# Two-layer cross-attention with windowed masked softmax and per-channel normalisation

A Trainium2 kernel in raw Bass, and a series of changes to it. Each change is traced through the code, then its result is given.

The kernel handles 16 batches of 128 channels by 1024 positions, software-pipelined: while the eight pairs of 64-wide windows of batch b run, the pieces named in `FRONT` prepare batch b+1 and `tail` finishes batch b-1. The tensor engine does the projections, the scores and the output sums. The scalar engine does the exponentials and most evictions, the vector engine does maxima, masks and normalisation, the Pool engine spreads the maxima and adds the residual, and the sync engine moves data. Two `misc` PSUM banks alternate among all projection uses, and `use` computes the turn number of each, which `take`, `put` and `evicted` turn into semaphore waits. `past` turns a per-batch count into a wait for most of the other semaphores, so all cross-engine order is explicit.

## The inputs

The reference program's inputs, by name, type and shape:

~~~text
x: float32 [16, 128, 1024]
ctx_4096: float32 [16, 128, 1024]
mask_Bx1x4096_ff1: float32 [16, 1, 1024]
L0_xattn_wq_rgb: float32 [128, 128]
L0_xattn_wk_rgb: float32 [128, 128]
L0_xattn_wv_rgb: float32 [128, 128]
L0_xattn_wq_point: float32 [128, 128]
L0_xattn_wk_point: float32 [128, 128]
L0_xattn_wv_point: float32 [128, 128]
L0_xattn_proj_r2p: float32 [128, 128]
L0_xattn_proj_p2r: float32 [128, 128]
L1_xattn_W_in: float32 [384, 128]
L1_xattn_b_in: float32 [384]
L1_xattn_W_out: float32 [128, 128]
L1_xattn_b_out: float32 [128]
~~~

## The kernel

This version passes the check below.

~~~python
from contextlib import ExitStack
import concourse.bass as bass
from concourse import mybir
B, C, T, H = 16, 128, 1024, 8
D = C // H
CH = 64
PR = 2 * CH
NP = T // PR
HALF = T // 2
SCALE = float(D) ** -0.5
NEG = -1.0e9
PTS = 2
OFF = -1.0e30
EPS = 1e-5
F32 = mybir.dt.float32
BF16 = mybir.dt.bfloat16
ALU = mybir.AluOpType
ACT = mybir.ActivationFunctionType
AX_X = mybir.AxisListType.X
TAIL = ["wo0", "wo1"]
FRONT = ["M", "A", "k0", "S", "k1", "V0", "QA", "V1", "PM", "y0", "y1", "q0", "q1"]
PLACE = {0: ["M"], 1: ["A", "k0"], 2: ["S", "k1"], 3: ["V0", "QA"], 4: ["V1", "PM"],
         5: ["y0", "y1"], 6: ["q0", "q1"], 7: []}
USES = len(TAIL) + len(FRONT)
def program(nc, x, g, xT, gT, mask, mask_ck, w_l0, w_v, w_qkv, wo, b_col, b_v, consts,
            indicator, out):
    with ExitStack() as ctx:
        def sb(name, shape, dt=F32):
            return ctx.enter_context(nc.sbuf_tensor(name, shape, dt))
        def ps(name):
            return ctx.enter_context(nc.psum_tensor(name, [C, HALF], F32))
        def sem(name):
            return ctx.enter_context(nc.semaphore(name))
        X = sb("X", [C, 2, T])
        G = sb("G", [C, 2, T])
        XT = sb("XT", [C, T])
        GT = sb("GT", [C, T])
        mrow = sb("mrow", [2, NP, CH])
        WL0 = sb("WL0", [C, 6, C])
        WV = sb("WV", [C, 2, C])
        WQKV = sb("WQKV", [C, 3, C])
        WOZ = sb("WOZ", [C, 4, C])
        bcol = sb("bcol", [C, 4])
        bv = sb("bv", [C, C])
        ident = sb("ident", [C, C])
        onesbd = sb("onesbd", [C, 2, D])
        offb = sb("offb", [C, C])
        i2b = sb("i2b", [C, CH], BF16)
        indb = sb("indb", [2, C], BF16)
        nb = sb("nb", [C, B * NP])
        halfneg = sb("halfneg", [C, 1])
        epsc = sb("epsc", [C, 1])
        carrier = sb("carrier", [C, 1])
        Msb = sb("Msb", [C, C])
        Asb = sb("Asb", [C, 2, C])
        Ssb = sb("Ssb", [C, 2, C])
        nmx0 = sb("nmx0", [C, 2])
        E0 = sb("E0", [C, 2, C])
        sum0 = sb("sum0", [C, 2])
        rs0 = sb("rs0", [C, 2])
        ET = sb("ET", [C, 2, C])
        QAsb = sb("QAsb", [C, 2, C])
        WY = sb("WY", [C, 2, C])
        Y = sb("Y", [C, 2, T])
        qs = sb("qs", [C, T])
        qb = sb("qb", [C, 2, T], BF16)
        ks = sb("ks", [C, 2, T])
        kb = sb("kb", [C, T], BF16)
        Qz0, Qz1 = sb("Qz0", [C, H, T]), sb("Qz1", [C, H, T])
        Kz0, Kz1 = sb("Kz0", [C, H, T], BF16), sb("Kz1", [C, H, T], BF16)
        Qz, Kz = [Qz0, Qz1], [Kz0, Kz1]
        Vz = sb("Vz", [C, 2, NP, H, 2, D])
        mbias = sb("mbias", [2, 2, NP, CH], BF16)
        nmx = sb("nmx", [C, 2, H], BF16)
        mex = sb("mex", [C, 2, H, CH], BF16)
        bones = sb("bones", [C, 2, CH], BF16)
        PT = sb("PT", [C, PTS, HALF])
        rden = sb("rden", [C, HALF])
        On = sb("On", [C, 2, NP, 2, CH])
        R = sb("R", [C, T])
        maskb = sb("maskb", [C, T])
        stats = sb("stats", [C, 2, 6])
        mv = sb("mv", [C, 2])
        ve = sb("ve", [C, 1])
        rstd = sb("rstd", [C, 1])
        misc = [ps("misc0"), ps("misc1")]
        MX = [ps("mx0"), ps("mx1")]
        SC = [ps("sc0"), ps("sc1")]
        PVb, DN = ps("pv"), ps("dn")
        consts_in = sem("consts_in")
        setup = sem("setup")
        setup_pool = sem("setup_pool")
        setup_act = sem("setup_act")
        zeroed_pool, zeroed_dve = sem("zeroed_pool"), sem("zeroed_dve")
        maskb_in = sem("maskb_in")
        turned_in = sem("turned_in")
        loaded = [sem("loaded0"), sem("loaded1")]
        misc_ready = [sem("misc_ready0"), sem("misc_ready1")]
        misc_out = [sem("misc_out0"), sem("misc_out1")]
        l0_max, l0_exp, l0_turned = sem("l0_max"), sem("l0_exp"), sem("l0_turned")
        cast_k, cast_q = sem("cast_k"), sem("cast_q")
        q_spread = [sem("q_spread0"), sem("q_spread1")]
        k_spread = [sem("k_spread0"), sem("k_spread1")]
        mbias_ready = sem("mbias_ready")
        mx_ready, mx_taken, m_ready = sem("mx_ready"), sem("mx_taken"), sem("m_ready")
        sc_ready, exp_done = sem("sc_ready"), sem("exp_done")
        pv_done = sem("pv_done")
        rden_done, norm_done = sem("rden_done"), sem("norm_done")
        added = sem("added")
        stats_done, aggr_done, ve_done, rstd_done = sem("stats_done"), sem("aggr_done"), sem("ve_done"), sem("rstd_done")
        normed = sem("normed")
        stored = sem("stored")
        NCONST = 11 + 16
        class At:
            def __init__(self, i, par):
                self.i, self.par = i, par
            def b(self, shift=0):
                return self.i * 2 + (self.par + shift)
            def first(self, shift=0):
                return isinstance(self.i, int) and self.b(shift) < 0
        def past(eng, s, at, per, shift, extra):
            if isinstance(at.i, int) and per * at.b(shift) + extra <= 0:
                return
            eng.wait_ge(s, at.i * (2 * per) + (per * (at.par + shift) + extra))
        def use(at, name):
            if at is None:
                n = FRONT.index(name)
                return n % 2, n // 2, 0
            n = USES * (at.par + 1) - 4 + (TAIL + FRONT).index(name)
            if at is LAST:
                n -= len(FRONT)
            return n % 2, n // 2, at.i * USES
        def wait_use(eng, sems, at, name, back):
            bank, turn, base = use(at, name)
            if isinstance(base, int) and base + turn + back <= 0:
                return
            eng.wait_ge(sems[bank], base + (turn + back))
        def take(eng, at, name):
            wait_use(eng, misc_ready, at, name, 1)
            return misc[use(at, name)[0]]
        def put(eng, at, name):
            wait_use(eng, misc_out, at, name, 0)
            return misc[use(at, name)[0]]
        def evicted(eng, at, name):
            wait_use(eng, misc_out, at, name, 1)
        def out_sem(at, name):
            return misc_out[use(at, name)[0]]
        def ready_sem(at, name):
            return misc_ready[use(at, name)[0]]
        START = At(-1, 1)
        def fr(at):
            return None if at is START else at
        def nxt(at):
            return (at.par + 1) % 2
        def batches(eng, body):
            body(START)
            body(At(0, 0))
            body(At(0, 1))
            with eng.Fori(1, B // 2 - 1) as i:
                body(At(i, 0))
                body(At(i, 1))
            body(At(B // 2 - 1, 0))
            body(At(B // 2 - 1, 1))
            body(None)
        def has_front(at):
            return at is START or not (isinstance(at.i, int) and at.b() == B - 1)
        def following(at):
            return At(at.i, 1) if at.par == 0 else At(at.i + 1, 0)
        LAST = At(B // 2, 0)
        def wait_spread(eng, sems, at, shift=0):
            par = (at.par + shift) % 2
            turn = (at.par + shift - par) // 2
            eng.wait_ge(sems[par], at.i * (16 * H) + 16 * H * (turn + 1))
        def wait_loaded(eng, at, shift):
            par = (at.par + shift) % 2
            turn = (at.par + shift - par) // 2
            eng.wait_ge(loaded[par], at.i * 32 + 32 * (turn + 1))
        block = ctx.enter_context(nc.Block())
        @block.sync
        def _(sp):
            def load(par, b):
                for dst, src in ((G, g), (X, x)):
                    sp.dma_start(dst[:, par, :], src[b]).then_inc(loaded[par], 16)
            def load_turned(b):
                for dst, src in ((XT, xT), (GT, gT)):
                    sp.dma_start(dst[:], src[b].rearrange("(p t) c -> p (t c)", t=T // C)).then_inc(turned_in, 16)
                sp.dma_start(mrow[:], mask[b].rearrange("o (p c k) -> (o c) p k", c=2, k=CH)).then_inc(turned_in, 16)
            def load_mask(b):
                sp.dma_start(maskb[:], mask[b].to_broadcast([C, T])).then_inc(maskb_in, 16)
            sp.dma_start(WL0[:], w_l0.rearrange("p (a c) -> p a c", c=C)).then_inc(consts_in, 16)
            load_turned(0)
            load(0, 0)
            for dst, src in ((WV, w_v.rearrange("p (a c) -> p a c", c=C)), (WQKV, w_qkv.rearrange("p (a c) -> p a c", c=C)),
                             (bcol[:, 0:3], b_col), (ident, consts[:, 0:C]),
                             (onesbd, consts[:, C:C + 2 * D].rearrange("p (c d) -> p c d", c=2)),
                             (Asb[:, 0, 0:CH], consts[:, 160:160 + CH]), (offb, consts[:, 224:224 + C]),
                             (nb, mask_ck), (Msb[0:2, :], indicator)):
                sp.dma_start(dst if dst.__class__ is bass.AP else dst[:], src).then_inc(consts_in, 16)
            sp.dma_start(bv[:], b_v.to_broadcast([C, C])).then_inc(consts_in, 16)
            sp.wait_ge(setup_pool, 1)
            for c in range(2):
                for hh in range(2):
                    for gg in range(4):
                        sp.dma_start(WOZ[32 * gg + D * c:32 * gg + D * c + D, 2 * c + hh, :],
                                     wo[D * (4 * hh + gg):D * (4 * hh + gg) + D, :]).then_inc(consts_in, 16)
            load_mask(0)
            load(1, 1)
            def body(at):
                if at is None:
                    at = LAST
                par, n = at.par, nxt(at)
                if at is START:
                    sp.wait_ge(zeroed_pool, 2)
                elif at.first(-1):
                    sp.wait_ge(zeroed_dve, 2)
                if at is START:
                    wait_use(sp, misc_ready, None, "M", 1)
                    sp.wait_ge(mbias_ready, 1)
                    load_turned(1)
                elif not (isinstance(at.i, int) and at.b(2) >= B):
                    evicted(sp, at, "S")
                    load_turned(at.b(2))
                    load(par, at.b(2))
                if at is not LAST and has_front(at):
                    past(sp, cast_k, at, 2, 1, 2)
                    for h in range(H):
                        sp.dma_start(Kz[n][D * h:D * h + D, h, :], kb[D * h:D * h + D, :]).then_inc(k_spread[n], 16)
                if at is not START and not at.first(-1):
                    past(sp, normed, at, 1, -1, 1)
                    sp.dma_start(out[at.b(-1)], R[:]).then_inc(stored, 16)
                    if at is not LAST:
                        load_mask(at.b())
                if at is not LAST and has_front(at):
                    evicted(sp, fr(at), "q1")
                    for h in range(H):
                        sp.dma_start(Qz[n][D * h:D * h + D, h, :], qs[D * h:D * h + D, :]).then_inc(q_spread[n], 16)
            batches(sp, body)
            sp.wait_ge(stored, 16 * B)
        @block.gpsimd
        def _(pool):
            pool.memset(WOZ[:], 0.0).then_inc(setup_pool, 1)
            pool.memset(Vz[:], 0.0).then_inc(setup_pool, 1)
            pool.memset(halfneg[:], -0.5).then_inc(setup_pool, 1)
            pool.memset(epsc[:], EPS).then_inc(setup_pool, 1)
            pool.memset(Kz0[:], 0.0).then_inc(zeroed_pool, 1)
            pool.memset(Qz0[:], 0.0).then_inc(zeroed_pool, 1)
            pool.wait_ge(setup_pool, 4)
            pool.wait_ge(setup, 4)
            def spread_max(at, p):
                n = NP * at.par + p
                past(pool, mx_taken, at, NP, 0, p + 1)
                past(pool, sc_ready, at, NP, 0, p - 1)
                nc.gpsimd.tensor_tensor(mex[:, n % 2], nmx[:, n % 2, :, None].to_broadcast([C, H, CH]),
                                        i2b[:, None, :].to_broadcast([C, H, CH]), ALU.mult).then_inc(m_ready, 1)
            def tail(at):
                evicted(pool, at, "wo0")
                evicted(pool, at, "wo1")
                nc.gpsimd.tensor_tensor(R[:], R[:], Y[:, nxt(at), :], ALU.add).then_inc(added, 1)
            def root(at):
                past(pool, aggr_done, at, 1, 0, 0)
                nc.gpsimd.tensor_tensor(ve[:], mv[:, 1:2], epsc[:], ALU.add).then_inc(ve_done, 1)
                past(pool, ve_done, at, 1, 0, 0)
                nc.gpsimd.tensor_tensor(rstd[:], ve[:], halfneg[:], ALU.pow).then_inc(rstd_done, 1)
            def body(at):
                if at is START:
                    spread_max(At(0, 0), 0)
                    return
                if at is None:
                    tail(LAST)
                    root(LAST)
                    return
                more = has_front(at)
                for p in range(NP):
                    if p + 1 < NP:
                        spread_max(at, p + 1)
                    elif more:
                        spread_max(following(at), 0)
                    if p == 1 and not at.first(-1):
                        tail(at)
                    if p == 3 and not at.first(-1):
                        root(at)
            batches(pool, body)
        @block.scalar
        def _(act):
            act.wait_ge(consts_in, 16 * NCONST)
            nc.scalar.mul(bcol[:, 3:4], bcol[:, 0:1], SCALE).then_inc(setup_act, 1)
            act.wait_ge(setup, 4)
            act.wait_ge(setup_act, 1)
            def front(at, name):
                n, a = nxt(at), fr(at)
                if name == "M":
                    src = take(act, a, name)
                    nc.scalar.copy(Msb[:], src[:, 0:C]).then_inc(out_sem(a, name), 1)
                if name == "A":
                    src = take(act, a, name)
                    nc.scalar.copy(Asb[:], src[:, 0:2 * C].rearrange("p (a c) -> p a c", a=2)).then_inc(out_sem(a, name), 1)
                if name == "S":
                    past(act, l0_max, at, 1, 1, 1)
                    for d in range(2):
                        nc.scalar.activation(E0[:, d, :], Ssb[:, d, :], ACT.Exp, bias=nmx0[:, d:d + 1],
                                             accum_out=sum0[:, d:d + 1]).then_inc(l0_exp, 1)
                if name == "QA":
                    src = take(act, a, name)
                    past(act, l0_turned, at, 2, 1, 2)
                    for d in range(2):
                        ins = nc.scalar.mul(QAsb[:, d, :], src[:, d * C:d * C + C], rs0[:, d:d + 1])
                    ins.then_inc(out_sem(a, name), 1)
                if name in ("y0", "y1"):
                    j = int(name[1])
                    src = take(act, a, name)
                    if j == 0:
                        past(act, added, at, 1, 0, 0)
                    nc.scalar.copy(Y[:, n, HALF * j:HALF * j + HALF], src[:]).then_inc(out_sem(a, name), 1)
                if name in ("q0", "q1"):
                    j = int(name[1])
                    src = take(act, a, name)
                    if j == 0:
                        past(act, mx_ready, at, NP, 0, 0)
                        past(act, sc_ready, at, NP, 0, 0)
                        if at is not START:
                            wait_spread(act, q_spread, at)
                    cols = slice(HALF * j, HALF * j + HALF)
                    nc.scalar.activation(qb[:, n, cols], src[:], ACT.Identity, bias=bcol[:, 3:4],
                                         scale=SCALE).then_inc(cast_q, 1)
                    nc.scalar.activation(qs[:, cols], src[:], ACT.Identity, bias=bcol[:, 3:4],
                                         scale=SCALE).then_inc(out_sem(a, name), 1)
                if name in ("k0", "k1"):
                    j = int(name[1])
                    src = take(act, a, name)
                    if j == 0:
                        past(act, sc_ready, at, NP, 0, 0)
                        past(act, mx_ready, at, NP, 0, 0)
                        if at is not START:
                            wait_spread(act, k_spread, at)
                    cols = slice(HALF * j, HALF * j + HALF)
                    nc.scalar.activation(kb[:, cols], src[:], ACT.Identity, bias=bcol[:, 1:2]).then_inc(cast_k, 1)
                    nc.scalar.activation(ks[:, n, cols], src[:], ACT.Identity,
                                         bias=bcol[:, 1:2]).then_inc(out_sem(a, name), 1)
            def body(at):
                if at is None:
                    return
                if at is START:
                    for name in FRONT:
                        front(at, name)
                    return
                for p in range(NP):
                    past(act, sc_ready, at, NP, 0, p + 1)
                    past(act, pv_done, at, NP, 0, p - 1)
                    exp_pair(at, p)
                    if has_front(at):
                        for name in PLACE[p]:
                            front(at, name)
            def exp_pair(at, p):
                n = NP * at.par + p
                col = nb[:, bass.ds(at.i * (2 * NP) + n, 1)] if not isinstance(at.i, int) else nb[:, 2 * NP * at.i + n:2 * NP * at.i + n + 1]
                nc.scalar.activation(PT[:, n % PTS, :], SC[n % 2][:], ACT.Exp, bias=col).then_inc(exp_done, 1)
            batches(act, body)
        @block.vector
        def _(dve):
            dve.wait_ge(consts_in, 16 * NCONST)
            dve.tensor_scalar(nb[:], nb[:], 0.0, NEG, ALU.is_le, ALU.mult).then_inc(setup, 1)
            dve.tensor_copy(i2b[:], Asb[:, 0, 0:CH]).then_inc(setup, 1)
            dve.tensor_copy(bones[:], onesbd[:, :, 0, None].to_broadcast([C, 2, CH])).then_inc(setup, 1)
            dve.tensor_copy(indb[:], Msb[0:2, :]).then_inc(setup, 1)
            dve.wait_ge(setup, 4)
            dve.wait_ge(setup_pool, 4)
            def tail(at):
                o = (at.par + 1) % 2
                past(dve, stored, at, 16, -1, 0)
                for c in range(2):
                    src = take(dve, at, f"wo{c}")
                    if c == 0:
                        past(dve, maskb_in, at, 16, 0, 0)
                    m = maskb[:].rearrange("p (n c k) -> p n c k", c=2, k=CH)[:, :, c, :]
                    r = R[:].rearrange("p (n c k) -> p n c k", c=2, k=CH)[:, :, c, :]
                    s = src[:].rearrange("p (n k) -> p n k", k=CH)
                    nc.vector.scalar_tensor_tensor(out=r, in0=s, scalar=bcol[:, 2:3], in1=m, op0=ALU.add,
                                                   op1=ALU.mult).then_inc(out_sem(at, f"wo{c}"), 1)
            def norm(at):
                past(dve, added, at, 1, 0, 0)
                for j in range(2):
                    nc.vector.bn_stats(stats[:, j, :], R[:, HALF * j:HALF * j + HALF]).then_inc(stats_done, 1)
                past(dve, stats_done, at, 2, 0, 0)
                nc.vector.memset(carrier[:], 0.0)
                nc.vector.bn_aggr(mv[:], stats[:].rearrange("p a s -> p (a s)")).then_inc(aggr_done, 1)
            def scale_out(at):
                past(dve, rstd_done, at, 1, 0, 0)
                nc.vector.tensor_scalar(R[:], R[:], mv[:, 0:1], rstd[:, 0:1], ALU.subtract,
                                        ALU.mult).then_inc(normed, 1)
            def mask_rows(at):
                past(dve, turned_in, at, 48, 1, 48)
                past(dve, mx_ready, at, NP, 0, 0)
                nc.vector.tensor_scalar(mbias[:, nxt(at)], mrow[:], 0.0, NEG, ALU.is_le,
                                        ALU.mult).then_inc(mbias_ready, 1)
            def front(at, name):
                n, a = nxt(at), fr(at)
                if name == "S":
                    src = take(dve, a, name)
                    nc.vector.scalar_tensor_tensor(
                        out=Ssb[:], in0=src[:, 0:2 * C].rearrange("p (a c) -> p a c", a=2), scalar=SCALE,
                        in1=offb[:, None, :].to_broadcast([C, 2, C]), op0=ALU.mult, op1=ALU.add).then_inc(out_sem(a, name), 1)
                    evicted(dve, a, name)
                    nc.vector.tensor_reduce(nmx0[:], Ssb[:], AX_X, ALU.max, negate=True).then_inc(l0_max, 1)
                if name == "QA":
                    past(dve, l0_exp, at, 2, 1, 2)
                    nc.vector.reciprocal(rs0[:], sum0[:]).then_inc(l0_turned, 1)
                    nc.vector.transpose(ET[:].rearrange("p a c -> p (a c)"), E0[:].rearrange("p a c -> p (a c)")).then_inc(l0_turned, 1)
                if name == "PM":
                    src = take(dve, a, name)
                    nc.vector.tensor_tensor(WY[:], src[:, 0:2 * C].rearrange("p (a c) -> p a c", a=2),
                                            ident[:, None, :].to_broadcast([C, 2, C]), ALU.add).then_inc(out_sem(a, name), 1)
                if name in ("V0", "V1"):
                    j = int(name[1])
                    src = take(dve, a, name)
                    past(dve, pv_done, at, NP, 0, 0)
                    for c in range(2):
                        rows = slice(CH * c, CH * c + CH)
                        o = Vz[rows, n, 4 * j:4 * j + 4, :, c, :]
                        s = src[rows, :].rearrange("p (n h d) -> p n h d", n=4, d=D)
                        bias = bv[rows, :].rearrange("p (h d) -> p h d", d=D)[:, None].to_broadcast([CH, 4, H, D])
                        ins = nc.vector.tensor_tensor(o, s, bias, ALU.add)
                    ins.then_inc(out_sem(a, name), 1)
            def maxima(at, p):
                n = NP * at.par + p
                past(dve, mx_ready, at, NP, 0, p + 1)
                past(dve, m_ready, at, NP, 0, p - 1)
                nc.vector.tensor_reduce(nmx[:, n % 2, :], MX[n % 2][:].rearrange("p (h k) -> p h k", h=H), AX_X,
                                        ALU.max, negate=True).then_inc(mx_taken, 1)
            def normalise(at, j):
                past(dve, pv_done, at, NP, 0, 4 * j + 4)
                nc.vector.reciprocal(rden[:], DN[:]).then_inc(rden_done, 1)
                past(dve, rden_done, at, 2, 0, j + 1)
                nc.vector.tensor_tensor(On[:, at.par, 4 * j:4 * j + 4].rearrange("p n a q -> p (n a q)"), PVb[:],
                                        rden[:], ALU.mult).then_inc(norm_done, 1)
            def body(at):
                if at is START:
                    mask_rows(at)
                    for name in FRONT:
                        front(at, name)
                    nc.vector.memset(Kz1[:], 0.0).then_inc(zeroed_dve, 1)
                    nc.vector.memset(Qz1[:], 0.0).then_inc(zeroed_dve, 1)
                    maxima(At(0, 0), 0)
                    return
                if at is None:
                    tail(LAST)
                    norm(LAST)
                    scale_out(LAST)
                    return
                more = has_front(at)
                for p in range(NP):
                    if p + 1 < NP:
                        maxima(at, p + 1)
                    elif more:
                        maxima(following(at), 0)
                    if p == 4:
                        normalise(at, 0)
                    if p == 0:
                        if not at.first(-1):
                            tail(at)
                        if more:
                            mask_rows(at)
                    if p == 2 and not at.first(-1):
                        norm(at)
                    if p == 4 and not at.first(-1):
                        scale_out(at)
                    if more:
                        for name in PLACE[p]:
                            front(at, name)
                normalise(at, 1)
            batches(dve, body)
        @block.tensor
        def _(pe):
            pe.wait_ge(consts_in, 16 * NCONST)
            pe.wait_ge(setup, 4)
            pe.wait_ge(setup_pool, 4)
            def front(at, name):
                n, a = nxt(at), fr(at)
                if name == "M":
                    past(pe, turned_in, at, 48, 1, 48)
                if name == "k0":
                    wait_loaded(pe, at, 1)
                dst = put(pe, a, name)
                if name == "M":
                    for t in range(T // C):
                        ins = pe.matmul(dst[:, 0:C], XT[:, C * t:C * t + C], GT[:, C * t:C * t + C],
                                        start=(t == 0), stop=(t == T // C - 1))
                if name == "A":
                    evicted(pe, a, "M")
                    ins = pe.matmul(dst[:, 0:2 * C], Msb[:], WL0[:, 0:2, :], start=True, stop=True)
                if name == "S":
                    evicted(pe, a, "A")
                    pe.matmul(dst[:, 0:C], Asb[:, 0, :], WL0[:, 2, :], start=True, stop=True)
                    ins = pe.matmul(dst[:, C:2 * C], WL0[:, 3, :], Asb[:, 1, :], start=True, stop=True)
                if name == "QA":
                    past(pe, l0_turned, at, 2, 1, 2)
                    pe.matmul(dst[:, 0:C], ET[:, 0, :], WL0[:, 4, :], start=True, stop=True)
                    ins = pe.matmul(dst[:, C:2 * C], ET[:, 1, :], WL0[:, 5, :], start=True, stop=True)
                if name == "PM":
                    evicted(pe, a, "QA")
                    pe.matmul(dst[:, 0:C], WV[:, 0, :], QAsb[:, 0, :], start=True, stop=True)
                    ins = pe.matmul(dst[:, C:2 * C], WV[:, 1, :], QAsb[:, 1, :], start=True, stop=True)
                if name in ("y0", "y1"):
                    evicted(pe, a, "PM")
                    cols = slice(HALF * int(name[1]), HALF * int(name[1]) + HALF)
                    pe.matmul(dst[:], WY[:, 0, :], G[:, n, cols], start=True, stop=False)
                    ins = pe.matmul(dst[:], WY[:, 1, :], X[:, n, cols], start=False, stop=True)
                if name in ("q0", "q1"):
                    cols = slice(HALF * int(name[1]), HALF * int(name[1]) + HALF)
                    ins = pe.matmul(dst[:], WQKV[:, 0, :], G[:, n, cols], start=True, stop=True)
                if name in ("k0", "k1"):
                    cols = slice(HALF * int(name[1]), HALF * int(name[1]) + HALF)
                    ins = pe.matmul(dst[:], WQKV[:, 1, :], G[:, n, cols], start=True, stop=True)
                if name in ("V0", "V1"):
                    for t in range(4):
                        c0 = HALF * int(name[1]) + C * t
                        ins = pe.matmul(dst[:, C * t:C * t + C], G[:, n, c0:c0 + C], WQKV[:, 2, :], start=True, stop=True)
                ins.then_inc(ready_sem(a, name), 1)
            def max_scores(at, p):
                n, par = NP * at.par + p, at.par
                if p == 0:
                    wait_spread(pe, k_spread, at)
                    past(pe, cast_q, at, 2, 0, 2)
                    past(pe, mbias_ready, at, 1, 0, 1)
                past(pe, mx_taken, at, NP, 0, p - 1)
                dst = MX[n % 2]
                for c in range(2):
                    cols = slice(PR * p + CH * c, PR * p + CH * c + CH)
                    pe.matmul(dst[CH * c:CH * c + CH, :], qb[:, par, cols], Kz[par][:, :, cols], start=True,
                              stop=False, skip_group_check=True)
                pe.matmul(dst[:], indb[:], mbias[:, par, p, None, :].to_broadcast([2, H, CH]), start=False, stop=True,
                          skip_group_check=True).then_inc(mx_ready, 1)
            def scores(at, p):
                n, par = NP * at.par + p, at.par
                if p == 0:
                    wait_spread(pe, q_spread, at)
                past(pe, exp_done, at, NP, 0, p - 1)
                dst = SC[n % 2]
                for c in range(2):
                    cols = slice(PR * p + CH * c, PR * p + CH * c + CH)
                    pe.matmul(dst[CH * c:CH * c + CH, :], ks[:, par, cols], Qz[par][:, :, cols], start=True,
                              stop=False, skip_group_check=True)
                past(pe, m_ready, at, NP, 0, p + 1)
                pe.matmul(dst[:], bones[:].rearrange("p c k -> p (c k)"), mex[:, n % 2].rearrange("p h q -> p (h q)"),
                          start=False, stop=True, skip_group_check=True).then_inc(sc_ready, 1)
            def outputs(at, p):
                n, par = NP * at.par + p, at.par
                past(pe, exp_done, at, NP, 0, p + 1)
                if p % 4 == 0:
                    past(pe, norm_done, at, 2, 0, p // 4)
                for h in range(H):
                    gg, hh = h % 4, h // 4
                    c0 = PR * (p % 4) + CH * hh
                    pe.matmul(PVb[32 * gg:32 * gg + 32, c0:c0 + CH], Vz[:, par, p, h].rearrange("p c d -> p (c d)"),
                              PT[:, n % PTS, CH * h:CH * h + CH], start=True, stop=True, tile_position=(0, 32 * gg))
                for gg in range(4):
                    rhs = PT[:, n % PTS, :].rearrange("p (a g q) -> p a g q", a=2, g=4)[:, :, gg, :]
                    ins = pe.matmul(DN[32 * gg:32 * gg + 32, PR * (p % 4):PR * (p % 4) + PR],
                                    onesbd[:].rearrange("p c d -> p (c d)"), rhs, start=True, stop=True,
                                    tile_position=(0, 32 * gg))
                ins.then_inc(pv_done, 1)
            def tail(at):
                o = (at.par + 1) % 2
                for c in range(2):
                    dst = put(pe, at, f"wo{c}")
                    if c == 0:
                        past(pe, norm_done, at, 2, 0, 0)
                    for hh in range(2):
                        ins = pe.matmul(dst[:], WOZ[:, 2 * c + hh, :], On[:, o, :, hh, :], start=(hh == 0), stop=(hh == 1))
                    ins.then_inc(ready_sem(at, f"wo{c}"), 1)
            def body(at):
                if at is START:
                    for name in FRONT:
                        front(at, name)
                    max_scores(At(0, 0), 0)
                    return
                if at is None:
                    tail(LAST)
                    return
                more = has_front(at)
                for p in range(NP):
                    scores(at, p)
                    if p + 1 < NP:
                        max_scores(at, p + 1)
                    elif more:
                        max_scores(following(at), 0)
                    if p:
                        outputs(at, p - 1)
                    if p == 0 and not at.first(-1):
                        tail(at)
                    if more:
                        for name in PLACE[p]:
                            front(at, name)
                outputs(at, NP - 1)
            batches(pe, body)
def kernel(**inputs):
    import numpy as np
    import concourse.bacc as bacc
    from concourse.bass_utils import run_bass_kernel_spmd
    a = {n: np.asarray(v) for n, v in inputs.items()}
    x, g, mask = a["x"], a["ctx_4096"], a["mask_Bx1x4096_ff1"]
    w = {n[len("L0_xattn_"):]: v for n, v in a.items() if n.startswith("L0_xattn_")}
    b_in = a["L1_xattn_b_in"]
    row = np.arange(C)
    consts = np.zeros((C, 224 + C), np.float32)
    consts[:, 0:C] = np.eye(C)
    consts[:, C:C + 2 * D] = row[:, None] // CH == np.arange(2 * D)[None, :] // D
    consts[:, 160:160 + CH] = row[:, None] % CH == np.arange(CH)[None, :]
    consts[:, 224:224 + C] = np.where(row[:, None] // D == row[None, :] // D, 0.0, OFF)
    indicator = (np.arange(2)[:, None] == row[None, :] // CH).astype(np.float32)
    arrays = {
        "x_in": x, "g_in": g, "xT_in": x.transpose(0, 2, 1), "gT_in": g.transpose(0, 2, 1), "mask_in": mask,
        "mask_ck_in": mask.reshape(B, NP, PR).transpose(2, 0, 1).reshape(PR, B * NP),
        "w_l0_in": np.concatenate([w["wq_rgb"].T, w["wk_rgb"].T, w["wk_point"].T, w["wq_point"].T,
                                   w["proj_p2r"].T, w["proj_r2p"].T], axis=1),
        "w_v_in": np.concatenate([w["wv_point"], w["wv_rgb"]], axis=1),
        "w_qkv_in": a["L1_xattn_W_in"].T, "wo_in": a["L1_xattn_W_out"].T,
        "b_col_in": np.stack([b_in[0:C], b_in[C:2 * C], a["L1_xattn_b_out"]], axis=1),
        "b_v_in": b_in[2 * C:3 * C].reshape(1, C), "consts_in": consts, "indicator_in": indicator,
    }
    arrays = {n: np.ascontiguousarray(v) for n, v in arrays.items()}
    nc = bacc.Bacc("TRN2", target_bir_lowering=False, num_devices=1)
    args = [nc.dram_tensor(n, v.shape, mybir.dt.from_np(v.dtype), kind="ExternalInput").ap() for n, v in arrays.items()]
    args.append(nc.dram_tensor("y_out", (B, C, T), F32, kind="ExternalOutput").ap())
    program(nc, *args)
    r = run_bass_kernel_spmd(nc, [arrays], core_ids=[0])
    return r.results[0]["y_out"]
~~~

## The check

Each version is built for the chip and then run in the instruction-level simulator with its race detector on. The run must end, and the outputs must be finite and agree with the reference within bounds. A version can fail by a data race (a PSUM bank conflict among them), a semaphore race, a deadlock, NaN or inf, wrong values, a read of memory that it has not written, or a refusal by the build. The simulator fills memory that was never written with NaN and refuses most reads of bytes that still belong to an earlier tile.

## Change 1, to the kernel above

~~~diff
--- before.py
+++ after.py
@@ -363,7 +363,7 @@
             dve.tensor_copy(bones[:], onesbd[:, :, 0, None].to_broadcast([C, 2, CH])).then_inc(setup, 1)
             dve.tensor_copy(indb[:], Msb[0:2, :]).then_inc(setup, 1)
             dve.wait_ge(setup, 4)
-            dve.wait_ge(setup_pool, 4)
+            dve.wait_ge(setup_pool, 3)
             def tail(at):
                 o = (at.par + 1) % 2
                 past(dve, stored, at, 16, -1, 0)
~~~

The vector engine's start-up wait on `setup_pool` is lowered from 4 to 3, while the waits of the other engines stay as they were. Two things are to be checked: whether `setup_pool` at 3 proves that the memset of `Vz` has finished before `V0` and `V1` write it, and whether the vector engine never touches `epsc`, the buffer of the fourth memset.

`pool` issues four memsets that each add 1 to `setup_pool`, in the order `WOZ`, `Vz`, `halfneg`, `epsc`. The Trainium skill (GPSIMD Engine Reference) states that a Q7 core goes on to the next instruction when it has finished its share of the current one, and that an instruction completes when all eight cores are done. The third increment, from `halfneg`, therefore comes after every core has finished its part of `Vz`. `V0` and `V1` also stand behind `take(dve, a, name)`, and the matmuls that feed it follow `pe.wait_ge(setup_pool, 4)`. Both orders put the zeros of `Vz` before the bias-added values.

`epsc` is named in its allocation, in the fourth memset and in `root`, as an input of `nc.gpsimd.tensor_tensor(ve[:], mv[:, 1:2], epsc[:], ALU.add)`. That runs on the Pool queue, behind its own `pool.wait_ge(setup_pool, 4)`. Of the four buffers the vector engine uses `Vz` alone. The semaphore still receives all four increments, so the waits of 4 on the other queues are met.

Verdict: it passes the check.

Result: the version passed the check.

## Change 2, to the kernel above

~~~diff
--- before.py
+++ after.py
@@ -75,7 +75,7 @@
         mex = sb("mex", [C, 2, H, CH], BF16)
         bones = sb("bones", [C, 2, CH], BF16)
         PT = sb("PT", [C, PTS, HALF])
-        rden = sb("rden", [C, HALF])
+        den = sb("den", [C, HALF])
         On = sb("On", [C, 2, NP, 2, CH])
         R = sb("R", [C, T])
         maskb = sb("maskb", [C, T])
@@ -105,6 +105,7 @@
         mx_ready, mx_taken, m_ready = sem("mx_ready"), sem("mx_taken"), sem("m_ready")
         sc_ready, exp_done = sem("sc_ready"), sem("exp_done")
         pv_done = sem("pv_done")
+        den_out, raw_out = sem("den_out"), sem("raw_out")
         rden_done, norm_done = sem("rden_done"), sem("norm_done")
         added = sem("added")
         stats_done, aggr_done, ve_done, rstd_done = sem("stats_done"), sem("aggr_done"), sem("ve_done"), sem("rstd_done")
@@ -209,31 +210,29 @@
                 if at is None:
                     at = LAST
                 par, n = at.par, nxt(at)
+                more = not (at is LAST or isinstance(at.i, int) and at.b(2) >= B)
+                if at is not START and more:
+                    wait_use(sp, misc_ready, at, "k0", 1)
+                    load(par, at.b(2))
                 if at is START:
                     sp.wait_ge(zeroed_pool, 2)
                 elif at.first(-1):
                     sp.wait_ge(zeroed_dve, 2)
-                if at is START:
-                    wait_use(sp, misc_ready, None, "M", 1)
-                    sp.wait_ge(mbias_ready, 1)
-                    load_turned(1)
-                elif not (isinstance(at.i, int) and at.b(2) >= B):
-                    evicted(sp, at, "S")
-                    load_turned(at.b(2))
-                    load(par, at.b(2))
                 if at is not LAST and has_front(at):
                     past(sp, cast_k, at, 2, 1, 2)
                     for h in range(H):
                         sp.dma_start(Kz[n][D * h:D * h + D, h, :], kb[D * h:D * h + D, :]).then_inc(k_spread[n], 16)
+                    evicted(sp, fr(at), "q1")
+                    for h in range(H):
+                        sp.dma_start(Qz[n][D * h:D * h + D, h, :], qs[D * h:D * h + D, :]).then_inc(q_spread[n], 16)
                 if at is not START and not at.first(-1):
                     past(sp, normed, at, 1, -1, 1)
                     sp.dma_start(out[at.b(-1)], R[:]).then_inc(stored, 16)
                     if at is not LAST:
                         load_mask(at.b())
-                if at is not LAST and has_front(at):
-                    evicted(sp, fr(at), "q1")
-                    for h in range(H):
-                        sp.dma_start(Qz[n][D * h:D * h + D, h, :], qs[D * h:D * h + D, :]).then_inc(q_spread[n], 16)
+                if more:
+                    evicted(sp, fr(at), "S")
+                    load_turned(at.b(2))
             batches(sp, body)
             sp.wait_ge(stored, 16 * B)
         @block.gpsimd
@@ -347,9 +346,18 @@
                     past(act, sc_ready, at, NP, 0, p + 1)
                     past(act, pv_done, at, NP, 0, p - 1)
                     exp_pair(at, p)
+                    if p == 4:
+                        sums(at, 0)
                     if has_front(at):
                         for name in PLACE[p]:
                             front(at, name)
+                sums(at, 1)
+            def sums(at, j):
+                past(act, pv_done, at, NP, 0, 4 * j + 4)
+                past(act, norm_done, at, 2, 0, j)
+                nc.scalar.copy(den[:], DN[:]).then_inc(den_out, 1)
+                nc.scalar.copy(On[:, at.par, 4 * j:4 * j + 4].rearrange("p n a q -> p (n a q)"),
+                               PVb[:]).then_inc(raw_out, 1)
             def exp_pair(at, p):
                 n = NP * at.par + p
                 col = nb[:, bass.ds(at.i * (2 * NP) + n, 1)] if not isinstance(at.i, int) else nb[:, 2 * NP * at.i + n:2 * NP * at.i + n + 1]
@@ -427,19 +435,20 @@
                 nc.vector.tensor_reduce(nmx[:, n % 2, :], MX[n % 2][:].rearrange("p (h k) -> p h k", h=H), AX_X,
                                         ALU.max, negate=True).then_inc(mx_taken, 1)
             def normalise(at, j):
-                past(dve, pv_done, at, NP, 0, 4 * j + 4)
-                nc.vector.reciprocal(rden[:], DN[:]).then_inc(rden_done, 1)
+                past(dve, den_out, at, 2, 0, j + 1)
+                nc.vector.reciprocal(den[:], den[:]).then_inc(rden_done, 1)
                 past(dve, rden_done, at, 2, 0, j + 1)
-                nc.vector.tensor_tensor(On[:, at.par, 4 * j:4 * j + 4].rearrange("p n a q -> p (n a q)"), PVb[:],
-                                        rden[:], ALU.mult).then_inc(norm_done, 1)
+                past(dve, raw_out, at, 2, 0, j + 1)
+                o = On[:, at.par, 4 * j:4 * j + 4].rearrange("p n a q -> p (n a q)")
+                nc.vector.tensor_tensor(o, o, den[:], ALU.mult).then_inc(norm_done, 1)
             def body(at):
                 if at is START:
                     mask_rows(at)
                     for name in FRONT:
                         front(at, name)
+                    maxima(At(0, 0), 0)
                     nc.vector.memset(Kz1[:], 0.0).then_inc(zeroed_dve, 1)
                     nc.vector.memset(Qz1[:], 0.0).then_inc(zeroed_dve, 1)
-                    maxima(At(0, 0), 0)
                     return
                 if at is None:
                     tail(LAST)
@@ -546,7 +555,7 @@
                 n, par = NP * at.par + p, at.par
                 past(pe, exp_done, at, NP, 0, p + 1)
                 if p % 4 == 0:
-                    past(pe, norm_done, at, 2, 0, p // 4)
+                    past(pe, raw_out, at, 2, 0, p // 4)
                 for h in range(H):
                     gg, hh = h % 4, h // 4
                     c0 = PR * (p % 4) + CH * hh
~~~

The scalar engine now copies `DN` and `PVb` into `den` and `On`, `normalise` works there in place, and the sync engine's loads, spreads and store are reordered. Two things are to be checked: whether `den_out`, `raw_out` and `norm_done` order every reuse of `den`, `On`, `DN` and `PVb`, and whether the `k0` wait before `load` follows the last reads of `G` and `X`.

For batch b, `sums(at, j)` waits for `pv_done` at 8b+4j+4, when that half's four pairs are in `DN` and `PVb`, and for `norm_done` at 2b+j, when the previous multiply has read `den`. It then copies `DN` (`den_out`) and `PVb` (`raw_out`), and `normalise` waits for 2b+j+1 of each. The next half's matmuls wait for `raw_out` at 2b+`p // 4`; the scalar queue is strict FIFO, so this covers the `DN` copy too. Slot `On[:, at.par]` was last read by `tail` in body b-1, ahead of batch b's `outputs` on the PE. Every rewrite follows its last reader.

`load(par, at.b(2))` in body b overwrites the `G` and `X` slot of batch b, read by the fronts of body b-1, which end with `q1`. `k0` of body b comes later on the PE, and the Trainium skill (TensorE: Matmul & The Clock Gate) states that matmuls start and complete in program order. Its `misc_ready` count proves those reads over. The spreads then wait for `cast_k` at p = 2 and `q1` at p = 6, the store for `normed` from p = 4 and `load_turned` for `S` at p = 2, all fed by DMAs of body b-1 or earlier, so the queue advances.

Verdict: it passes the check.

Result: the version passed the check.

## Change 3, to the kernel above

~~~diff
--- before.py
+++ after.py
@@ -18,9 +18,9 @@
 ACT = mybir.ActivationFunctionType
 AX_X = mybir.AxisListType.X
 TAIL = ["wo0", "wo1"]
-FRONT = ["M", "A", "k0", "S", "k1", "V0", "QA", "V1", "PM", "y0", "y1", "q0", "q1"]
-PLACE = {0: ["M"], 1: ["A", "k0"], 2: ["S", "k1"], 3: ["V0", "QA"], 4: ["V1", "PM"],
-         5: ["y0", "y1"], 6: ["q0", "q1"], 7: []}
+FRONT = ["k0", "k1", "q0", "q1", "M", "V0", "A", "V1", "S", "QA", "PM", "y0", "y1"]
+PLACE = {0: ["k0", "k1"], 1: ["q0", "q1"], 2: ["M", "V0"], 3: ["A", "V1"], 4: ["S"], 5: ["QA"],
+         6: ["PM"], 7: ["y0", "y1"]}
 USES = len(TAIL) + len(FRONT)
 def program(nc, x, g, xT, gT, mask, mask_ck, w_l0, w_v, w_qkv, wo, b_col, b_v, consts,
             indicator, out):
~~~

`FRONT` and `PLACE` are reordered so that `k0`, `k1`, `q0` and `q1` come first and `y0`, `y1` last. Two things are to be checked: whether the sync engine's waits on `S`, `cast_k`, `normed` and `q1` can all be met in their printed order, and whether the waits in `k0` and `q0` still protect `kb`, `ks`, `qs` and `qb` from early overwriting.

In body b the sync engine waits for `S` (now p = 4), `cast_k` at 2b+4 (p = 0), `normed` at b (`scale_out`, p = 4) and `q1` (p = 1). Pairs 0 to 4 consume what its body b-1, or for the first bodies the preamble, issued: the turned and plain inputs of batch b+1, the spreads of batch b, the store of batch b-2 and the mask of batch b-1. The earliest consumer of body b's own DMAs is `max_scores(following(at), 0)` at p = 7, which needs `k_spread` for batch b+1, issued after `S`. At `START` the wait is for `M`, behind only `k0` to `q1`, whose inputs the preamble loads. All four waits are met in printed order.

`k0` writes `kb` and `ks[:, n]`. `wait_spread(act, k_spread, at)` counts batch b's eight DMAs of 16, so the copies out of `kb` are done, and `sc_ready` at 8b ends the score matmuls of batch b-1, the readers of that `ks` slot. `q0` waits for `q_spread` for `qs`, and for `mx_ready` at 8b, which ends the reads of `qb[:, n]`. Nothing is overwritten early.

Verdict: it passes the check.

Result: the version passed the check.

## Change 4, on top of change 2

~~~diff
--- before.py
+++ after.py
@@ -18,9 +18,9 @@
 ACT = mybir.ActivationFunctionType
 AX_X = mybir.AxisListType.X
 TAIL = ["wo0", "wo1"]
-FRONT = ["M", "A", "k0", "S", "k1", "V0", "QA", "V1", "PM", "y0", "y1", "q0", "q1"]
-PLACE = {0: ["M"], 1: ["A", "k0"], 2: ["S", "k1"], 3: ["V0", "QA"], 4: ["V1", "PM"],
-         5: ["y0", "y1"], 6: ["q0", "q1"], 7: []}
+FRONT = ["k0", "k1", "q0", "q1", "M", "V0", "A", "V1", "S", "QA", "PM", "y0", "y1"]
+PLACE = {0: ["k0", "k1"], 1: ["q0", "q1"], 2: ["M", "V0"], 3: ["A", "V1"], 4: ["S"], 5: ["QA"],
+         6: ["PM"], 7: ["y0", "y1"]}
 USES = len(TAIL) + len(FRONT)
 def program(nc, x, g, xT, gT, mask, mask_ck, w_l0, w_v, w_qkv, wo, b_col, b_v, consts,
             indicator, out):
~~~

`FRONT` and `PLACE` are reordered to put the `k` and `q` projections first and `y0`, `y1` last. Two things are to be checked: whether `misc_ready` for `k0`, now the first use in `FRONT`, proves that the reads of `G` and `X` in the slot `load` overwrites are over, and whether every engine meets the `misc` uses in the new order without a cycle of waits.

`load(par, at.b(2))` in body b rewrites the slot of `G` and `X` that held batch b. The fronts of body b-1 read that slot, and the last of them in the new list is `y1` at p = 7, which reads both buffers. `k0` of body b is issued on the PE after `y1`, and matmuls complete in program order. For body 0, `use` gives 15 - 4 + 2 = 13, which is bank 1, turn 6, so the wait is for `misc_ready[1]` at 7; the 13 uses of `START` are numbers 0 to 12, all before it. The count proves the reads over.

`PLACE` from 0 to 7, joined together, is exactly `FRONT`, with `tail` ahead of it at p = 0 on the PE and the vector engine. The sync engine's waits in body b fall at `k0` and `cast_k` (p = 0), `q1` (p = 1), `normed` and `S` (p = 4), fed by DMAs of its body b-1 or earlier. At p = 4 the PE issues `outputs(at, 3)`, the scalar engine `sums(at, 0)` and the vector engine `normalise(at, 0)`, each before its part of `S`. No wait points back, so no circle forms.

Verdict: it passes the check.

Result: the version passed the check.
